# A change to a kernel

A Trainium2 kernel in raw Bass. Each change is traced through the code before it is run; then its result is given, and at the end why.

## The inputs

From the reference program:

~~~python
kernel_name = 'mk_sandwich_d2_jaxref_r8_407d20'
~~~

The reference program's inputs, by name, type and shape:

~~~text
L0_attn_z: float32 [16, 512, 128]
L0_attn_ln_scale: float32 [128]
L0_attn_ln_bias: float32 [128]
L0_attn_w_qkv: float32 [128, 384]
L0_attn_w_proj: float32 [128, 128]
L0_attn_b_proj: float32 [128]
L0_ffn_kernel: bfloat16 [128, 128]
L0_ffn_input_scale: float32 [1]
L0_ffn_kernel_scale: float32 [1]
L0_ffn_bias: bfloat16 [128]
L1_attn_W_in: float32 [512, 128]
L1_attn_conv_w: float32 [256, 1, 4]
L1_attn_conv_b: float32 [256]
L1_attn_W_gates: float32 [512, 256]
L1_attn_b_gates: float32 [512]
L1_attn_forget_base: float32 [256]
L1_attn_W_out: float32 [128, 256]
L1_attn_gamma1: float32 [128]
L1_attn_gamma2: float32 [128]
L1_attn_W_grow: float32 [512, 128]
L1_attn_W_shrink: float32 [128, 256]
L1_ffn_w_gate: float32 [128, 8]
L1_ffn_w_expert: float32 [128, 128]
L1_ffn_b_expert: float32 [128]
~~~

## The kernel

This version passes the check below. Parts that the changes do not touch are left out, as marked.

~~~python
from contextlib import ExitStack
import concourse.bass as bass
from concourse import mybir
ALU = mybir.AluOpType
ACT = mybir.ActivationFunctionType
AX_X = mybir.AxisListType.X
F32 = mybir.dt.float32
BF16 = mybir.dt.bfloat16
U32 = mybir.dt.uint32
P = 128
D = 128
EPS = 1e-5
TWO_ONES = 1.0 + 0x3F80 / 2.0 ** 23
def wait(eng, sem, value):
    if isinstance(value, int):
        if value > 0:
            eng.wait_ge(sem, value)
    else:
        eng.wait_ge(sem, value)
def wait_apart(eng, sem, value, past_wait):
    wait(eng, sem, value)
    if not isinstance(value, int):
        eng.sem_inc(past_wait, 1)
# ... lines 24 to 43 left out
def attention_phase(nc, ctx, sems, psum, x_in, x_all, w, consts, NB):
    C = x_in.shape[1] // P
# ... lines 46 to 52 left out
    KROWS = SPLIT * HD
    MROWS = 2
# ... lines 55 to 110 left out
    x_loaded, past_wait = sems["x_loaded"], sems["past_wait"]
# ... lines 112 to 118 left out
    def live(i, off):
        return not isinstance(i, int) or 0 <= i + off < NB
# ... lines 121 to 128 left out
    def tensor(pe, i, par, extra=None, steps=range(32)):
        def score_max(p, c):
# ... lines 131 to 137 left out
            for h in (1, 0):
                rows = slice(64 * h, 64 * h + KROWS)
                mm = nc.tensor.matmul(score_ps[c % 2][:, h, :], q_stack[bpar][rows, j, c * P:(c + 1) * P],
                                      k_stack[bpar][rows, j, :], start=True, stop=True)
            mm.then_inc(s["max_ps"], 1)
        def score_t(slot, g):
# ... lines 144 to 149 left out
            rows = slice(64 * h, 64 * h + KROWS + MROWS)
            nc.tensor.matmul(st_ps[h][:, :], k_stack[par][rows, p, c * P:(c + 1) * P],
                             q_stack[par][rows, p, :], start=True, stop=True).then_inc(s["st_ready"], 1)
# ... lines 153 to 333 left out
    def vector(dve, i, par, extra=None, steps=range(32)):
# ... lines 335 to 347 left out
        def split_max(half, b):
# ... lines 349 to 354 left out
            nc.vector.tensor_tensor(max_parts[:, :, :, 1], m, max_parts[:, :, :, 0], ALU.subtract)\
                .then_inc(s["max_split"], 1)
        def behind(u):
            q = s["quant_step"]
            b = i - 2
            if u == 0 and live(i, -2):
                wait(dve, q, 9 * b + 5)
                nc.vector.tensor_scalar(y_absmax[:, :], y_absmax[:, :], 464.0, 464.0, ALU.max, ALU.subtract)\
# ... lines 363 to 411 left out
            if u == 28 and live(i, -1):
                wait(dve, q, 9 * b + 3)
                wait(dve, s["yT_ps"], b)
                nc.vector.tensor_tensor(y_q[:, :, :].rearrange("p c d -> p (c d)"), y_sum[:, :], y_grid[:, :],
                                        ALU.subtract).then_inc(q, 1)
# ... lines 417 to 443 left out
    def per_token(x):
        return x.unsqueeze(2).to_broadcast([P, C, D])
    PARTS = ("z_res", "zn", "x1", "f_b", "y", "split", "x2", "x2_out")
    def pool(gp, i, par, extra=None, parts=PARTS):
        TT, TS = nc.gpsimd.tensor_tensor, nc.gpsimd.tensor_scalar
# ... lines 449 to 453 left out
        def split(n, parts, rest):
            b = i + 2
            wait_apart(gp, s[n + "_hi"], 2 * (b + 1), past_wait)
            TT(rest[:, :], rest[:, :], parts[:, 0, :], ALU.subtract).then_inc(s[n + "_lo"], 1)
# ... lines 458 to 460 left out
            TT(parts[:, 2, :], rest[:, :], parts[:, 1, :], ALU.subtract).then_inc(s[n + "_lo"], 1)
        if "z_res" in parts and live(i, -1):
# ... lines 463 to 465 left out
            TT(z_res[:, :, :], x_of(b), per_token(mean_rs[:, b, 0, :]), ALU.subtract).then_inc(q, 1)
            wait_apart(gp, q, at0 + 1, past_wait)
            TT(z_res[:, :, :], z_res[:, :, :], per_token(mean_rs[:, b, 1, :]), ALU.mult).then_inc(q, 1)
# ... lines 469 to 473 left out
        if "zn" in parts and live(i, 2):
# ... lines 475 to 492 left out
            TT(centred[:, :, :], x_of(b), per_token(mean_rs[:, b, 0, :]), ALU.subtract).then_inc(q, 1)
            wait_apart(gp, q, at0 + 9, past_wait)
            wait_apart(gp, s["znT_ps"], b, past_wait)
            TT(zn[:, :, :], centred[:, :, :], per_token(t(5)), ALU.mult).then_inc(s["zn_ready"], 1)
# ... lines 497 to 517 left out
        if "y" in parts and live(i, -1):
# ... lines 519 to 522 left out
            TT(att_c[:, :, :], x_of(b), per_token(mv_c[:, :, 0]), ALU.subtract).then_inc(q, 1)
# ... lines 524 to 527 left out
            TT(y_bf[:, :, :], att_c[:, :, :], per_token(t(1)), ALU.mult).then_inc(q, 1)
# ... lines 529 to 535 left out
        if "x2" in parts and live(i, -2):
# ... lines 537 to 542 left out
            TT(f_c[:, :, :], f_b[:, :, :], per_token(tiny_bf[:, 0, :]), ALU.subtract).then_inc(q, 1)
# ... lines 544 to 550 left out
        if "x2_out" in parts and live(i, -2):
# ... lines 552 to 554 left out
            TT(f_c[:, :, :], f_c[:, :, :], per_token(t(7)), ALU.mult).then_inc(q, 1)
# ... lines 556 to 607 left out
def hawk_moe_phase(nc, ctx, sems, psum, x_all, slots, padded, acc_y, spare, ahead, w, consts, out, NB, T):
    C = T // P
# ... lines 610 to 626 left out
    stats = {n: (sb(f"bn_{n}", [P, C, 6]), sb(f"mv_{n}", [P, C, 2])) for n in ("t", "x3", "y", "y_odd")}
# ... lines 628 to 647 left out
    names = ("stat_x2_raw stat_x2 root_x rs_x2_step xn_step xn_ready xT_ps xT_ready xc_ps xc_copied conv_init conv_step gate_ps gate_ready "
# ... lines 649 to 651 left out
             "stat_x3_raw stat_x3 rs_x3_step h4_ready h4T_ps h4T_ready y_ps y_ready stat_y_raw stat_y rs_y_step "
             "taps_set top_step exps_ready route_step count_step cum_ready place_step yc_ready yn_ready yn_part x4_ready").split()
    s = {n: ctx.enter_context(nc.semaphore("l1_" + n)) for n in names}
    past_wait = sems["past_wait"]
    def live(i, off):
        return not isinstance(i, int) or 0 <= i + off < NB
# ... lines 658 to 672 left out
        TT, TS = nc.gpsimd.tensor_tensor, nc.gpsimd.tensor_scalar
# ... lines 674 to 681 left out
    def normed_x(gp, b):
        TT = nc.gpsimd.tensor_tensor
        per_token = lambda x: x.unsqueeze(2).to_broadcast([P, C, D])
        rows = lambda x: x.rearrange("p (c d) -> p c d", c=C)
        wait_apart(gp, s["xT_ps"], b, past_wait)
        wait_apart(gp, s["root_x"], b + 1, past_wait)
        TT(rows(xn), rows(x_all[:, b, :]), per_token(mv_x2[:, b, :, 0]), ALU.subtract).then_inc(s["xn_step"], 1)
        wait_apart(gp, s["xn_step"], b + 1, past_wait)
        TT(rows(xn), rows(xn), per_token(rs_x2[:, 2, b, :]), ALU.mult).then_inc(s["xn_ready"], 1)
# ... lines 691 to 976 left out
            par = i % 2
            if live(i, 0):
                wait(act, s["gate_ps"], i + 1)
                wait(act, s["gh_ready"], 2 * (i - 1))
                A(gate_g[par], pair0[:, :, :], ACT.Gelu).then_inc(s["gate_ready"], 1)
        def residual(i):
            par = i % 2
            if live(i, -1):
                b = i - 1
                wait(act, s["rs_x2_step"], 4 * (b + 1))
                wait(act, s["t_ready"], b - 1)
                wait(act, s["xn2_ready"], b - 1)
                for c in range(C):
                    A(zx[(par + 1) & 1][:, c * D:(c + 1) * D], x_all[:, b, c * D:(c + 1) * D], ACT.Identity,
                      bias=rs_x2[:, 3, b, c:c + 1], scale=rs_x2[:, 1, b, c:c + 1])\
                        .then_inc(s["z3_ready"], 1)
        if drain:
            decay(NB)
            route_exps(NB)
            square(NB)
            gate_in(NB)
            one_minus(NB)
            root(NB)
            mean_square(NB)
            residual(NB)
            nc.scalar.preload_act_table_set("gelu_and_others")
            xn2_t(NB)
            grow_gelu(NB)
            mean_square(NB + 1)
            xn2_t(NB + 1)
            h4_t(NB)
            grow_gelu(NB + 1)
            route_exps(NB + 1)
            h4_t(NB + 1)
            route_exps(NB + 2)
            h4_t(NB + 2)
            route_exps(NB + 3)
        else:
            decay(i)
            route_exps(i)
            point(between, i, "alpha")
            mean_square(i)
            square(i)
            x_t(i)
            one_minus(i)
            root(i)
            point(between, i, "root")
            nc.scalar.preload_act_table_set("gelu_and_others")
            gate_in(i)
            point(between, i, "inp")
            xn2_t(i)
            convolved(i)
            point(between, i, "conv")
            grow_gelu(i)
            h4_t(i)
            gate(i)
            point(between, i, "gate")
            nc.scalar.preload_act_table_set("exp_and_others")
            residual(i)
    def vector(dve, i, par, between=None, drain=False):
        TT, TS, STT = nc.vector.tensor_tensor, nc.vector.tensor_scalar, nc.vector.scalar_tensor_tensor
        chunk = lambda x: (lambda c: x[:, c * D:(c + 1) * D])
        x_chunk = lambda b: (lambda c: x_all[:, b, c * D:(c + 1) * D])
        par1 = (par + 1) & 1
        def raw(which, name, src):
            raw_stats(nc, stats[which][0], src, s[f"stat_{name}_raw"], C)
        def aggregate(which, name, b):
            mean_var(nc, dve, *stats[which], s[f"stat_{name}_raw"], s[f"stat_{name}"], C, b, past_wait)
        def scaled(dst, src, mv, r, done):
            for c in range(C):
                TS(dst[:, c * D:(c + 1) * D], src(c), mv[:, c, 0:1], r[:, c:c + 1], ALU.subtract, ALU.mult)\
                    .then_inc(done, 1)
        def taps(which):
            q, at = s["conv_step"], (TAPS - 1) * i
            for tap in which:
                if tap == 0:
                    wait(dve, s["xc_copied"], i + 1)
                    wait(dve, s["conv_init"], 2 * i + 1)
                else:
                    wait(dve, q, at + tap)
                STT(conv[par][:, 1, :], xc_pad[:, tap:tap + T], consts["conv_w"][:, 1, tap:tap + 1],
                    conv[par][:, 1, :], ALU.mult, ALU.add).then_inc(q, 1)
        def y_of(i):
            return (acc_y, "y_odd") if i == NB + 2 else (y, "y")
        def largest(i):
            b, q = i - 4, s["top_step"]
            wait(dve, s["y_ps"], b + 1)
            nc.vector.tensor_reduce(top[:, 0, :].rearrange("p (n c) -> p n c", n=2), log_ps, AX_X, ALU.max)\
                .then_inc(q, 1)
        def below_largest(i):
            b, q = i - 4, s["top_step"]
            wait(dve, q, 2 * b + 1)
            wait(dve, s["route_step"], 5 * b)
            wait(dve, s["exps_ready"], b)
            TT(by_bank(shifted[:, :, :]), log_ps,
               by_bank(top[:, 0, :].unsqueeze(2)).to_broadcast([P, 2, 2, E]), ALU.subtract).then_inc(q, 1)
        def stats_y(i):
            if live(i, -4):
                aggregate(y_of(i)[1], "y", i - 4)
        def routed(i):
            if live(i, -4):
                b = i - 4
                y, which = y_of(i)
                wait(dve, s["y_ps"], b + 1)
                if i > NB + 2:
                    largest(i)
                    below_largest(i)
                if i > NB + 1:
                    wait(dve, s["x4_ready"], b - 1)
                else:
                    wait(dve, s["yc_ready"], b)
                TT(y.rearrange("p (n c d) -> p n c d", n=2, c=2), y_ps,
                   consts["b_expert"][:, :].unsqueeze(1).unsqueeze(1).to_broadcast([P, 2, 2, D]), ALU.add).then_inc(s["y_ready"], 1)
                if i <= NB + 2:
                    largest(i)
                wait(dve, s["y_ready"], b + 1)
                raw(which, "y", chunk(y))
                if i <= NB + 2:
                    below_largest(i)
                    stats_y(i)
        def routed_out(i):
            b = i - 4
            y, which = y_of(i)
            wait(dve, s["rs_y_step"], 5 * (b + 1))
            scaled(y, chunk(y), stats[which][1], rs["y"][:, 2, :], s["yn_part"])
            wait(dve, s["yn_part"], C * (i - NB))
            TT(x_all[:, b, :], x_all[:, b, :], y, ALU.add).then_inc(s["x4_ready"], 1)
        def ranks(i):
            if live(i, -4):
                b = i - 4
                q, at = s["route_step"], 5 * b
                wait(dve, s["top_step"], 2 * (b + 1))
                STT(ranked[:, :, :], shifted[:, :, :], 0.0, consts["rev"][:, :, :], ALU.is_ge, ALU.mult).then_inc(q, 1)
                wait(dve, q, at + 1)
                nc.vector.tensor_reduce(top[:, 1, :], ranked[:, :, :], AX_X, ALU.max).then_inc(q, 1)
                wait(dve, q, at + 2)
                wait(dve, s["cum_ready"], b)
                wait(dve, s["place_step"], 3 * b)
                TT(chosen[:, :, :], consts["rev"][:, :, :], top[:, 1, :].unsqueeze(2).to_broadcast([P, C, E]),
                   ALU.is_equal).then_inc(q, 1)
        def sum_h(i):
            par = i % 2
            if live(i, -2):
                b = i - 2
                wait(dve, s["wout_ps"], b + 1)
                wait(dve, s["z3_ready"], C * (b + 1))
                TT(zx[par], zx[par], bank_o[:, :], ALU.add).then_inc(s["xh_ready"], 1)
        def sum_t(i):
            par1 = (i + 1) % 2
            if live(i, -3):
                b = i - 3
                wait(dve, s["shrink_ps"], b + 1)
                wait(dve, s["x3_ready"], b)
                TT(t, zx[par1], bank_y[:, :], ALU.add).then_inc(s["t_ready"], 1)
                wait(dve, s["t_ready"], b + 1)
                raw("t", "t", chunk(t))
        def stats_t(i):
            if live(i, -3):
                aggregate("t", "t", i - 3)
        def stats_ahead(i):
            if i in (5, 6):
                x2_stats(dve, EARLY + i - 5)
        def exps_sum(i):
            if live(i, -4):
                b = i - 4
                q, at = s["route_step"], 5 * b
                wait(dve, s["exps_ready"], b + 1)
                nc.vector.tensor_reduce(top[:, 2, :], exps[:, :, :], AX_X, ALU.add).then_inc(q, 1)
        def exps_inv(i):
            if live(i, -4):
                b = i - 4
                q, at = s["route_step"], 5 * b
                wait(dve, q, at + 4)
                wait(dve, s["rs_y_step"], 5 * b - 4)
                nc.vector.reciprocal(top[:, 3, :], top[:, 2, :]).then_inc(q, 1)
        def norm_t(i):
            if live(i, -3):
                b = i - 3
                wait(dve, s["rs_t_step"], 2 * (b + 1))
                scaled(t, chunk(t), stats["t"][1], rs["t"][:, 1, :], s["tn_ready"])
        def counts_of(i):
# ... lines 1158 to 1184 left out
        def place_sum(i):
            if live(i, -4):
# ... lines 1187 to 1194 left out
                wait(dve, s["rs_y_step"], 5 * b)
# ... lines 1196 to 1199 left out
        def norm_x3(i):
            if live(i, -3):
# ... lines 1202 to 1204 left out
                scaled(h4, x_chunk(b), stats["x3"][1], rs["x3"][:, 1, :], s["h4_ready"])
# ... lines 1206 to 1272 left out
            routed_out(NB + 2)
            routed(NB + 3)
            ranks(NB + 3)
            exps_sum(NB + 3)
            exps_inv(NB + 3)
            stats_y(NB + 3)
            place(NB + 3)
            place_sum(NB + 3)
            routed_out(NB + 3)
        else:
            routed(i)
            sum_h(i)
            point(between, i, "xh")
            sum_t(i)
            stats_t(i)
            ranks(i)
            stats_ahead(i)
            exps_sum(i)
            exps_inv(i)
            norm_t(i)
            counts_of(i)
            raw_x3(i)
            stats_x3(i)
            gated_in(i)
            point(between, i, "u")
            place(i)
            place_sum(i)
            first_tap(i)
            norm_x3(i)
            other_taps(i)
            point(between, i, "taps")
            scan(i)
            grow_mul(i)
            point(between, i, "grown")
    def pool(gp, i, par, between=None, drain=False):
        TT, TS = nc.gpsimd.tensor_tensor, nc.gpsimd.tensor_scalar
        half_neg = consts["pow"][:, 0, :]
        per_token = lambda x: x.unsqueeze(2).to_broadcast([P, C, D])
        rows = lambda x: x.rearrange("p (c d) -> p c d", c=C)
        def rsqrt(name, b):
            q, mv, r = s[f"rs_{name}_step"], stats[name][1], rs[name]
            wait_apart(gp, s[f"stat_{name}"], C * (b + 1), past_wait)
            TS(r[:, 0, :], mv[:, :, 1], EPS, None, ALU.add).then_inc(q, 1)
            wait_apart(gp, q, 2 * b + 1, past_wait)
            TT(r[:, 1, :], r[:, 0, :], half_neg, ALU.pow).then_inc(q, 1)
        def x4(b):
            wait_apart(gp, s["yn_ready"], b + 1, past_wait)
            TT(x_all[:, b, :], x_all[:, b, :], acc_y, ALU.add).then_inc(s["x4_ready"], 1)
        def x_normed(i):
            if live(i, 0) and i > 3:
                normed_x(gp, i)
        def x4_late(i):
            if live(i, -5) and i <= NB:
                x4(i - 5)
        def norm_h(i):
            par = i % 2
            if live(i, -2):
                b = i - 2
                q, r = s["rs_h_step"], rs["h"]
                wait_apart(gp, s["stat_h"], C * (b + 1), past_wait)
                TS(r[:, 0, :], h_sum[:, :], 1.0 / D, None, ALU.mult).then_inc(q, 1)
                wait_apart(gp, q, 2 * b + 1, past_wait)
                TT(r[:, 2, :], r[:, 0, :], half_neg, ALU.pow).then_inc(q, 1)
                wait_apart(gp, q, 2 * b + 2, past_wait)
                wait_apart(gp, s["xn2T_ps"], b, past_wait)
                TT(rows(xn2), rows(zx[par]), per_token(r[:, 2, :]), ALU.mult).then_inc(s["xn2_ready"], 1)
        def root_t(i):
            if live(i, -3):
                rsqrt("t", i - 3)
        def root_ahead(i):
            if live(i, 1) and i > 2:
                root_x(gp, i + 1)
        def x3_sum(i):
            if live(i, -3):
                b = i - 3
                wait_apart(gp, s["tn_ready"], C * (b + 1), past_wait)
                TT(x_all[:, b, :], x_all[:, b, :], t, ALU.add).then_inc(s["x3_ready"], 1)
        def roots_ahead(i):
            if live(i, 0) and i > 1:
                roots_z(gp, i)
# ... lines 1353 to 1358 stand in the diff
                q, at = s["rs_y_step"], 5 * b
                wait_apart(gp, s["route_step"], 5 * (b + 1), past_wait)
                TT(top[:, 4, :], top[:, 3, :], top[:, 3, :], ALU.mult).then_inc(q, 1)
                wait_apart(gp, q, at + 1, past_wait)
                wait_apart(gp, s["stat_y"], C * (b + 1), past_wait)
                var = stats["y_odd" if i == NB + 2 else "y"][1][:, :, 1]
                TT(top[:, 5, :], top[:, 4, :], var, ALU.mult).then_inc(q, 1)
                wait_apart(gp, q, at + 2, past_wait)
# ... lines 1367 to 1376 stand in the diff
                wait_apart(gp, s["place_step"], 3 * (b + 1), past_wait)
                wait_apart(gp, s["rs_y_step"], 5 * b + 4, past_wait)
                TT(rs["y"][:, 2, :], rs["y"][:, 1, :], top[:, 7, :], ALU.mult).then_inc(s["rs_y_step"], 1)
                if i > NB:
                    return
                wait_apart(gp, s["yc_ready"], b + 1, past_wait)
                wait_apart(gp, s["rs_y_step"], 5 * (b + 1), past_wait)
                TT(rows(acc_y), rows(acc_y), per_token(rs["y"][:, 2, :]), ALU.mult).then_inc(s["yn_ready"], 1)
                if i >= NB:
                    x4(b)
        def gate_mul(i):
            par = i % 2
            if live(i, -1):
                b = i - 1
                wait_apart(gp, s["h_ready"], 2 * (b + 1), past_wait)
                wait_apart(gp, s["gate_ready"], b + 1, past_wait)
                wait_apart(gp, s["wout_ps"], b, past_wait)
                for n in range(2):
                    TT(gh[:, n, :], h[:, n, :], gate_g[(par + 1) & 1][:, n, :], ALU.mult).then_inc(s["gh_ready"], 1)
        if drain:
            routed_root(NB - 1)
# ... lines 1398 to 1403 stand in the diff
            x3_sum(NB)
            routed_sum(NB)
            norm_h(NB + 1)
            root_x3(NB)
            root_t(NB + 1)
            x3_sum(NB + 1)
            root_x3(NB + 1)
            root_t(NB + 2)
            x3_sum(NB + 2)
            root_x3(NB + 2)
            routed_root(NB + 1)
            routed_sum(NB + 1)
            routed_root(NB + 2)
            routed_sum(NB + 2)
            routed_root(NB + 3)
            routed_sum(NB + 3)
        else:
            x_normed(i)
            routed_root(i - 1)
            norm_h(i)
            point(between, i, "xn2")
            root_t(i)
            root_ahead(i)
            x3_sum(i)
            routed_sum(i - 1)
            root_x3(i)
# ... lines 1430 to 1435 stand in the diff
        if u == 14:
            wait(pe, s["xn_ready"], 1)
            wait(pe, sems["max_read"], 32 * NB)
            for c in range(C):
                mm = nc.tensor.transpose(pair1[:, 0, c * P:(c + 1) * P], xn[:, c * P:(c + 1) * P], consts["ident"][:, :])
            mm.then_inc(s["xT_ps"], 1)
        if u == 17:
            wait(pe, s["xT_ready"], 1)
            wait(pe, s["taps_set"], 1)
        if 17 <= u < 17 + TAPS:
            tap = u - 17
            nc.tensor.matmul(pair0[:, 0, :], w["in_tap"][:, tap, :], xT_pad[:, tap:tap + T],
                             start=(tap == 0), stop=(tap == TAPS - 1))
        if u == 17 + TAPS:
            nc.tensor.matmul(pair0[:, 1, :], w["in"][:, 0, 3 * P:4 * P], xT, start=True, stop=True)\
                .then_inc(s["xc_ps"], 1)
        if u in (27, 28):
            n = u - 27
            mm = nc.tensor.matmul(pair1[:, n, :], w["in"][:, 0, n * P:(n + 1) * P], xT, start=True, stop=True)
            if n == 1:
                mm.then_inc(s["gate_ps"], 1)
    def early_scalar(act, u):
        A = nc.scalar.activation
        if u == 15:
            wait(act, s["xT_ps"], 1)
            A(xT, pair1[:, 0, :], ACT.Copy, scale=consts["gamma1"][:, 0:1]).then_inc(s["xT_ready"], 1)
        if u == 23:
            wait(act, s["xc_ps"], 1)
            A(xc_pad[:, TAPS - 1:], pair0[:, 1, :], ACT.Copy).then_inc(s["xc_copied"], 1)
        if u == 24:
            A(conv[0][:, 1, :], pair0[:, 1, :], ACT.Identity, bias=consts["conv_b"][:, 1:2],
              scale=consts["conv_w"][:, 1, TAPS - 1:TAPS]).then_inc(s["conv_init"], 1)
        if u == 25:
            A(conv[0][:, 0, :], pair0[:, 0, :], ACT.Identity, bias=consts["conv_b"][:, 0:1])\
                .then_inc(s["conv_init"], 1)
        if u == 31:
            wait(act, s["gate_ps"], 1)
            A(gate_g[0], pair1[:, :, :], ACT.Gelu).then_inc(s["gate_ready"], 1)
    def early_vector(dve, u):
        if u == 1:
            x2_stats(dve, 0)
        if 14 <= u < 13 + EARLY:
            x2_stats(dve, u - 13)
        if u == 13:
            nc.vector.tensor_tensor(w["in_tap"][:, :, :], w["in_tap"][:, :, :],
                                    w["in"][:, 0:1, 2 * P:3 * P].to_broadcast([P, 4, P]), ALU.mult)\
                .then_inc(s["taps_set"], 1)
        if u == 28:
            for tap in range(TAPS - 1):
                if tap == 0:
                    wait(dve, s["xc_copied"], 1)
                    wait(dve, s["conv_init"], 1)
                else:
                    wait(dve, s["conv_step"], tap)
                nc.vector.scalar_tensor_tensor(conv[0][:, 1, :], xc_pad[:, tap:tap + T], consts["conv_w"][:, 1, tap:tap + 1],
                                               conv[0][:, 1, :], ALU.mult, ALU.add).then_inc(s["conv_step"], 1)
    def early_pool(gp):
        root_x(gp, 0)
        normed_x(gp, 0)
    def ahead_pool(gp, b):
        root_x(gp, b)
        normed_x(gp, b)
    def first_half(eng):
        wait(eng, sems["pv_done"], 16 * (NB - 1))
    def all_free(eng):
        wait(eng, sems["pv_done"], 16 * NB)
        wait(eng, sems["max_read"], 32 * NB)
        wait(eng, sems["exp_done"], 64 * NB)
        wait(eng, sems["acc_read"], 2 * NB)
    def iterate(eng, step, between=None):
        for i in range(1, NB):
            step(eng, i, i % 2, between)
        step(eng, NB, NB % 2, drain=True)
    def store(sp, stored):
        with sp.Fori(0, NB) as b:
            wait_apart(sp, s["x4_ready"], b + 1, past_wait)
            sp.dma_start(out[b].rearrange("(c p) d -> p c d", p=P),
                         x_all[:, b, :].rearrange("p (c d) -> p c d", c=C)).then_inc(stored, 16)
        sp.wait_ge(stored, 16 * NB)
    return {"tensor": tensor, "scalar": scalar, "vector": vector, "pool": pool, "store": store,
            "first_half": first_half, "all_free": all_free, "iterate": iterate, "early_tensor": early_tensor, "early_scalar": early_scalar, "early_vector": early_vector, "early_pool": early_pool, "ahead_pool": ahead_pool, "roots_z": roots_z,
            "counts": counts, "xc_pad": xc_pad, "xT_pad": xT_pad}
def build(nc, a, out):
    x_in = a["z"]
    NB, T = x_in.shape[0], x_in.shape[1]
    C = T // P
    E = a["w_gate"].shape[1]
    with ExitStack() as ctx:
# ... lines 1524 to 1668 left out
        def _(dve):
# ... lines 1670 to 1684 left out
            TS(ffn_over, ffn_scaled, 464.0, 464.0, ALU.max, ALU.subtract).then_inc(dve_const, 1)
            TS(ffn_under, ffn_scaled, -464.0, 464.0, ALU.min, ALU.add).then_inc(dve_const, 1)
            dve.wait_ge(dve_const, 2)
            nc.vector.tensor_tensor(ffn_over, ffn_over, ffn_under, ALU.subtract)\
# ... lines 1689 to 1698 left out
            nc.vector.tensor_tensor(ffn_scaled, ffn_scaled, ffn_grid, ALU.subtract)\
# ... lines 1700 to 1831 left out
def layouts(i):
    import numpy as np
    D = 128
    qkv = np.asarray(i["L0_attn_w_qkv"]).reshape(D, 8, 2, 8, 3)
    a = {"z": i["L0_attn_z"]}
    for n, which in (("w_q", 0), ("w_k", 1)):
# ... lines 1838 to 1866 left out
~~~

## The check

Each version is built for the chip and then run in the instruction-level simulator with its race detector on. The run must end, and the outputs must be finite and agree with the reference within bounds. A version can fail by a data race, a semaphore race, a deadlock, NaN or inf, wrong values, a read of memory that it has not written, or a refusal by the build. The simulator fills memory that was never written with NaN and refuses most reads of bytes that still belong to an earlier tile.

## Change 1, to the kernel above

~~~diff
--- before.py
+++ after.py
@@ -1353,6 +1353,12 @@
         def root_x3(i):
             if live(i, -3):
                 rsqrt("x3", i - 3)
+        def routed_mean(i):
+            if live(i, -4):
+                b = i - 4
+                wait_apart(gp, s["stat_y"], C * (b + 1), past_wait)
+                wait_apart(gp, s["x4_ready"], b, past_wait)
+                TT(rows(acc_y), rows(y), per_token(stats["y"][1][:, :, 0]), ALU.subtract).then_inc(s["yc_ready"], 1)
         def routed_root(i):
             if live(i, -4):
                 b = i - 4
@@ -1367,10 +1373,6 @@
                 TS(rs["y"][:, 0, :], top[:, 5, :], EPS, None, ALU.add).then_inc(q, 1)
                 wait_apart(gp, q, at + 3, past_wait)
                 TT(rs["y"][:, 1, :], rs["y"][:, 0, :], half_neg, ALU.pow).then_inc(q, 1)
-                if i > NB:
-                    return
-                wait_apart(gp, s["x4_ready"], b, past_wait)
-                TT(rows(acc_y), rows(y), per_token(stats["y"][1][:, :, 0]), ALU.subtract).then_inc(s["yc_ready"], 1)
         def routed_sum(i):
             if live(i, -4):
                 b = i - 4
@@ -1398,6 +1400,7 @@
             routed_sum(NB - 1)
             x4_late(NB)
             norm_h(NB)
+            routed_mean(NB)
             gate_mul(NB)
             routed_root(NB)
             root_t(NB)
@@ -1430,6 +1433,7 @@
             point(between, i, "x3")
             x4_late(i)
             roots_ahead(i)
+            routed_mean(i)
             gate_mul(i)
             point(between, i, "gh")
     def early_tensor(pe, u):
~~~

### Trace

1. Hunks in order.
 - Hunk 1 adds `routed_mean(i)` on Pool for b = i-4: it waits `stat_y` ≥ C(b+1) and `x4_ready` ≥ b, writes `acc_y` = `y` minus the mean column of `stats["y"][1]`, and increments `yc_ready`.
 - Hunk 2 removes that subtract, its `x4_ready` wait and the `i > NB` return from the end of `routed_root`.
 - Hunk 3 calls `routed_mean(NB)` in the drain, after `norm_h(NB)` and before `gate_mul(NB)` and `routed_root(NB)`.
 - Hunk 4 calls `routed_mean(i)` after `roots_ahead(i)`; `routed_root(i)` still runs in trip i+1 through `routed_root(i - 1)`.

2. Are the counts complete? Trip 4 gives b = 0, trip 5 b = 1, trip NB-1 b = NB-5, and the drain b = NB-4. `yc_ready` therefore ends at NB-3. Vector's last wait on it is in `routed(NB+1)`, `wait(dve, s["yc_ready"], b)` with b = NB-3. `routed_sum(i - 1)` in trip 5 needs `yc_ready` ≥ 1, which trip 4 supplied. The counts balance.

3. Could the moved waits block Pool for ever? `x4_ready` ≥ b = i-4 needs x4 of batch i-5, and `x4_late(i)` stands just before and issues it; the drain has `x4_late(NB)`. `stat_y` ≥ C(b+1) comes from `stats_y(i)` inside Vector's `routed(i)`, the first item of Vector's trip i. The inputs printed for `routed(i)` are `y_ps`, `yc_ready` ≥ i-4 (from Pool trip i-1), `route_step` and `exps_ready`. No printed line makes a cycle.

4. Is `acc_y` overwritten while still in use? The multiply of batch b-1 increments `yn_ready`; x4 waits that and then increments `x4_ready`; `routed_mean` waits `x4_ready` ≥ b. The new write follows both readers. Its inputs `y` and the mean are ready: `stat_y` follows the raw statistics, which follow the `y_ready` wait. All operands are SBUF tiles already used by the same instruction, so legality is unchanged.

5. `yc_ready` also let Vector reuse buffers. `routed(i+1)` waits `yc_ready` ≥ b+1, then rewrites `y`, runs `raw`, and through `stats_y(i+1)` rewrites `stats["y"][1]`. Who still reads batch b's values? `y` is read by `routed_mean`, whose increment covers it. The variance column is read in `routed_root(i)`: `TT(top[:, 5, :], top[:, 4, :], var, ALU.mult)`.

6. Before the change, the subtract followed `wait_apart(gp, q, at + 3, past_wait)`, and the third step had itself waited `at + 2`, which means the variance multiply was complete. Hence `yc_ready` implied that the variance had been read. After the change, the increment occurs in Pool trip i, and the variance read is in trip i+1, behind `gate_mul(i)` and `x_normed(i+1)`.

7. Numbers: b = 0, i = 4. Pool trip 4 puts `yc_ready` at 1. Vector trip 5 passes `yc_ready` ≥ 1 and runs `stats_y(5)`, writing `stats["y"][1]` for batch 1. Pool trip 5 runs `routed_root(4)`, waiting `route_step` ≥ 5 and `stat_y` ≥ C, both already met, then reads the variance.

8. Does another wait order them? In `routed(5)`, `below_largest` waits `top_step` ≥ 3, `route_step` ≥ 5 and `exps_ready` ≥ 1, none raised by Pool after the read. The `rs_y_step` waits: `exps_inv(4)` has b = 0 and waits -4; `exps_inv(5)` waits 1, after `stats_y(5)`; `place_sum(4)` waits 0. None precedes the rewrite. The body of `mean_var` is left out; its arguments include the raw and done semaphores, and not `rs_y_step`.

9. Could `y_ps` carry the order through TensorE? It would need a Pool result issued after the variance read. After the last two steps of `routed_root(4)`, which raise only `rs_y_step`, the next such results in trip 5 are from `norm_h(5)`, which needs `stat_h` for a batch that `sum_h(5)` produces. Vector issues `sum_h(5)` after `routed(5)`, so `y_ps` for `routed(5)` depending on it would already be a cycle. `x_normed(5)` precedes the read and orders nothing after it.

10. The drain repeats the pattern: `routed(NB)` rewrites the same tile after `yc_ready` = NB-4, while `routed_root(NB - 1)` still has to read its variance. The separate `y_odd` tile serves only NB+2.

11. Two engines touch `stats["y"][1]`, Vector writing and Pool reading, and in trips 5 to NB-1 and the drain's `routed(NB)` nothing holds the rewrite behind the variance read of the batch before. The Trainium skill's overview says engines are independent and meet only through semaphores. The missing order holds on every schedule, whereas a wrong variance needs Vector to win. A data race report is expected first.

Verdict before the run: it fails with a data race (chance of passing: 6 in 100).

### Result

The version failed with a data race.

~~~text
RaceCondition: Single-core race (core 0)
READ(mv_y) without proper synchronization with prior op WRITE(mv_y) which is DVE instruction #1562, but this READ is only synchronized with DVE instructions through #1553.
Prior Instruction I-6318 : DVE BNStatsAggregate wait:S[l1_stat_y_raw]>=8 out=[dt.float32@mv_y_set:[[8, 128], [1, 2]]] in=[dt.float32@bn_y_set:[[24, 128], [1, 6]]]  update:S[l1_stat_y]++1
Current Instruction I-2743 :  PL TensorTensor wait:S[l1_stat_y]>=4 out=[dt.float32@top_set+20:[[32, 128], [1, 4]]] in=[dt.float32@top_set+16:[[32, 128], [1, 4]], dt.float32@mv_y_set+1:[[8, 128], [2, 4]]] op=AluOpType.mult  update:S[l1_rs_y_step]++1
~~~

## Trying a fix

Steps 5 to 8 already found this fault. The message confirms it: the `mv_y` write waits `l1_stat_y_raw` >= 8, batch 1, while the Pool multiply that waits `l1_stat_y` >= 4 reads batch 0's variance. A repair can hold `stats_y` until that multiply completes, while `yc_ready` stays early.

~~~diff
--- before.py
+++ after.py
@@ -1073,4 +1073,6 @@
         def stats_y(i):
             if live(i, -4):
+                if i <= NB + 1:
+                    wait(dve, s["rs_y_step"], 5 * (i - 4) - 3)
                 aggregate(y_of(i)[1], "y", i - 4)
         def routed(i):
~~~

The variance multiply of batch b-1 brings `rs_y_step` to 5b-3, and the next increment waits for that count, so the new wait is exact. Pool reaches the multiply before `routed_mean(i)`, and the old `yc_ready` wait needed it too, so no new cycle appears. `NB + 2` writes `mv_y_odd` and `NB + 3` follows `routed_out(NB + 2)`; both skip the wait. The remaining risk is another order that `yc_ready` carried into left-out lines. Chance of passing: 88 in 100.

The patched version passed the check.

The pass confirms that the `rs_y_step` wait orders the aggregate after the variance read, through the drain up to `NB + 1`; the patched version was not run on a chip. It cures the fault. Up to `NB + 1` it gives up part of the change's overlap: `yc_ready` still frees `y` early for the bias add and raw statistics, but the aggregate waits for Pool's multiply. The run does not test the early release alone.

## Why change 1 failed

The deciding rule is in the code: a semaphore frees a buffer only for reads finished before its increment. Before the change, the subtract stood at the end of `routed_root`, behind `wait_apart(gp, q, at + 3, past_wait)`, so `yc_ready` implied that the variance had been read.

The Trainium skill's overview calls unsynchronised access by two engines a real hazard, so a chip could normalise batch 0 with batch 1's variance (not run).

The trace in hindsight. Steps 6 and 7 decided it: they found what `yc_ready` had implied and which aggregate could pass the read.

Step 8's "None precedes the rewrite" is right only of waits that can block: `exps_inv(4)` and `place_sum(4)` stand before it on Vector, but their counts, -4 and 0, order nothing. The step also leaned on the left-out body of `mean_var`, and step 9 on unprinted producers of `stat_h` and `y_ps`. The missing synchronisation in the message settles both for the reported pair. Step 10's drain pair is not named by the message; the patched version covers it too, because its `rs_y_step` wait runs up to `NB + 1`.

To carry over. When an instruction that raises a buffer-release semaphore moves earlier, list every access that the old position implied was finished and the new one does not, other columns of the same tile included, and find the wait that still covers each.
